# A change to a kernel

A Trainium2 kernel in raw Bass. Each change is traced through the code before it is run; then its result is given, and at the end why.

## The inputs

From the reference program:

~~~python
kernel_name = 'mk_decoder_postln_d1_seqx_r8_873c4c'
~~~

The reference program's inputs, by name, type and shape:

~~~text
x: float32 [16, 64, 256]
ctx_2048: float32 [16, 64, 256]
L0_attn_w_qc: float32 [256, 128]
L0_attn_w_qup: float32 [128, 2048]
L0_attn_w_kv_b: float32 [256, 128]
L0_attn_w_z_b: float32 [256, 128]
L0_attn_bias_b: float32 [32, 128]
L0_attn_w_k: float32 [256, 128]
L0_attn_w_v: float32 [256, 128]
L0_attn_wi_kv: float32 [256, 64]
L0_attn_wi_z: float32 [256, 64]
L0_attn_bias_i: float32 [32, 64]
L0_attn_w_dq: float32 [256, 64]
L0_attn_w_iuq: float32 [64, 256]
L0_attn_w_w: float32 [256, 4]
L0_attn_q_norm_w: float32 [128]
L0_attn_k_norm_w: float32 [128]
L0_attn_sink_logit: float32 [16]
L0_attn_group_w: float32 [4, 512, 64]
L0_attn_final_w: float32 [256, 256]
L0_xattn_decay: float32 [1, 16, 1]
L0_ffn_gate_w: float32 [8, 256]
L0_ffn_w1: float32 [8, 352, 256]
L0_ffn_w2: float32 [8, 256, 176]
L0_ffn_shared_gate_up_w: float32 [1408, 256]
L0_ffn_shared_down_w: float32 [256, 704]
L0_ffn_shared_gate_w: float32 [1, 256]
~~~

## The kernel

This version passes the check below. Parts that the changes do not touch are left out, as marked.

~~~python
from contextlib import ExitStack
import concourse.bass as bass
from concourse import mybir
F32 = mybir.dt.float32
F32R = mybir.dt.float32r
BF16 = mybir.dt.bfloat16
U32 = mybir.dt.uint32
ALU = mybir.AluOpType
ACT = mybir.ActivationFunctionType
AX_X = mybir.AxisListType.X
P = 128
BATCH, SEQ, HID = 16, 64, 256
TOK = BATCH * SEQ
TILES = TOK // P
KH = HID // P
HEADS, D, ROT = 16, 128, 64
HALF = HEADS // 2
UNITS = 2 * TILES
GROUPS, GDIM = 4, 64
BLK = 32
EXPERTS, I_MOE, I_SH = 8, 176, 704
MOE_ROWS = EXPERTS * I_MOE
FT = -(-(MOE_ROWS + I_SH) // P)
GATES = EXPERTS + 1
CHUNK = 512
TPC = CHUNK // P
LAG = 2
WB = 4
# ... lines 29 to 31 left out
def build(nc, x, xT, ctxT, w_qc, w_qup, w_kv, w_z, biasT, w_k, w_v, knw, qnw, sink, gw, fw, decay,
          gates, wffn, cosT, sinT, mask, ident, late, sel, iota, out):
    with ExitStack() as ctx:
# ... lines 35 to 38 left out
        def sem(name):
            return ctx.enter_context(nc.semaphore(name))
        ps_q = psum("ps_q", [P, 1024])
        ps_t = psum("ps_t", [P, 1024])
        ps_s = psum("ps_s", [P, 1024])
        ps_p = psum("ps_p", [P, 512])
        ps_o = psum("ps_o", [P, 512])
# ... lines 46 to 67 left out
        id_sb = sb("id_sb", [P, P])
# ... lines 69 to 71 left out
        sel_sb = sb("sel_sb", [3 * GATES, FT * P], BF16)
# ... lines 73 to 121 left out
        x1p = sb("x1p", [P, 2, HID])
        x1 = sb("x1", [P, 2, HID])
        x2p = sb("x2p", [P, 2, HID])
        x2 = sb("x2", [P, 2, HID])
# ... lines 126 to 131 left out
        x2T = ctx_sb
        x2T_hi = sb("x2T_hi", [P, KH, TOK], F32R)
        x2T_lo = sb("x2T_lo", [P, KH, TOK], F32R)
        lgT = sb("lgT", [GATES, CHUNK])
        lg = sb("lg", [P, TPC, GATES])
        lmax = sb("lmax", [P, TPC])
        ex = sb("ex", [P, TPC, GATES])
        top = sb("top", [P, TPC, 8])
        topi = sb("topi", [P, TPC, 8], U32)
        topf = sb("topf", [P, TPC, 2])
        pick = sb("pick", [P, 2, TPC, EXPERTS])
        den = sb("den", [P, TPC])
        cw = sb("cw", [P, TPC, GATES])
        cres = sb("cres", [P, 2, TPC, GATES])
        cparts = sb("cparts", [P, TPC, 3, GATES], BF16)
        cT = z_sb[0:3 * GATES].rearrange("p b m -> p (b m)").bitcast(BF16).rearrange("p (c n) -> p c n", c=2)
        w_raw = w_raws[:].rearrange("p (b n) -> p b n", b=WB)
        w_hi = whi_buf[:].rearrange("p (b n) -> p b n", b=WB)
        w_lo = wlo_buf[:].rearrange("p (b n) -> p b n", b=WB)
        act_g = q_a[:].rearrange("p u h d -> p u (h d)")
        act_c = q_b[:].rearrange("p u h d -> p u (h d)")
        h_sb = s_sb[:].rearrange("p u h j -> p u (h j)")
# ... lines 154 to 160 stand in the diff
        y_out = qs[:].rearrange("p u h d -> p (u h d)").rearrange("p (t n) -> p t n", n=HID)
        ld = {n: sem("ld_" + n) for n in ("wqc", "wk", "wv", "wc", "gw", "fw", "x", "norm", "rope",
                                           "mask", "id", "ctx", "decay", "late", "gates", "route", "bias")}
        ld_xT = [sem("ld_xT0"), sem("ld_xT1")]
        ld_wqup = [sem("ld_wqup0"), sem("ld_wqup1")]
        ld_w = [sem(f"ld_w{i}") for i in range(WB)]
        s_const, s_table = sem("s_const"), sem("s_table")
        s_qc_mm, s_v_mm, s_k_mm, s_c_mm = sem("s_qc_mm"), sem("s_v_mm"), sem("s_k_mm"), sem("s_c_mm")
        s_qc_hi, s_qc_lo, s_v_hi, s_v_lo = sem("s_qc_hi"), sem("s_qc_lo"), sem("s_v_hi"), sem("s_v_lo")
        s_wqup_hi, s_gw_hi, s_gw_lo = sem("s_wqup_hi"), sem("s_gw_hi"), sem("s_gw_lo")
        s_k_sq, s_k_ss, s_k_r, s_k_dve, s_k_t, s_kT = (sem("s_k_sq"), sem("s_k_ss"), sem("s_k_r"), sem("s_k_dve"),
                                                      sem("s_k_t"), sem("s_kT"))
        s_z, s_z_exp, s_c_act, s_skv_r, s_skv_mm = (sem("s_z"), sem("s_z_exp"), sem("s_c_act"),
                                                   sem("s_skv_r"), sem("s_skv_mm"))
        s_skv = sem("s_skv")
        s_kvx, s_scan, s_r_t, s_r1 = sem("s_kvx"), sem("s_scan"), sem("s_r_t"), sem("s_r1")
        s_q_mm, s_qs, s_q_sq, s_rope, s_q_ss, s_q_r = (sem("s_q_mm"), sem("s_qs"), sem("s_q_sq"), sem("s_rope"),
                                                      sem("s_q_ss"), sem("s_q_r"))
        s_rot, s_qT_t, s_qT, s_s_mm, s_s1, s_mask, s_max, s_sub = (sem("s_rot"), sem("s_qT_t"), sem("s_qT"),
                                                                  sem("s_s_mm"), sem("s_s1"), sem("s_mask"),
                                                                  sem("s_max"), sem("s_sub"))
        s_exp, s_l, s_norm, s_pT_t, s_pT, s_pv = (sem("s_exp"), sem("s_l"), sem("s_norm"), sem("s_pT_t"),
                                                 sem("s_pT"), sem("s_pv"))
        s_vg_mm, s_vg_tok = sem("s_vg_mm"), sem("s_vg_tok")
        s_vg = [sem("s_vg0"), sem("s_vg1")]
        s_oT, s_fin = sem("s_oT"), sem("s_fin")
        s_x1p, s_ln1, s_rs1, s_ln2, s_rs2, s_x2, s_x2_t, s_x2T, s_x2hi, s_x2lo = (
            sem("s_x1p"), sem("s_ln1"), sem("s_rs1"), sem("s_ln2"), sem("s_rs2"), sem("s_x2"), sem("s_x2_t"),
            sem("s_x2T"), sem("s_x2hi"), sem("s_x2lo"))
        s_lnc = sem("s_lnc")
        s_wqup_lo0, s_wqup_lo1 = sem("s_wqup_lo0"), sem("s_wqup_lo1")
        s_first, s_idb = sem("s_first"), sem("s_idb")
        s_pool, s_scan_in, s_skv_ss, s_mx, s_l0 = (sem("s_pool"), sem("s_scan_in"), sem("s_skv_ss"), sem("s_mx"),
                                                  sem("s_l0"))
        s_lg_mm, s_lgT, s_lg_t, s_lg, s_lsub, s_lexp, s_rt, s_cw, s_c_t, s_cT = (
            sem("s_lg_mm"), sem("s_lgT"), sem("s_lg_t"), sem("s_lg"), sem("s_lsub"), sem("s_lexp"), sem("s_rt"),
            sem("s_cw"), sem("s_c_t"), sem("s_cT"))
        s_whi, s_wlo, s_g_mm, s_u_mm, s_cb, s_silu, s_gc, s_h, s_hhi, s_hlo, s_dn = (
# ... lines 199 to 212 stand in the diff
            def load(dst, src, s):
                sp.dma_start(dst, src).then_inc(s, 16)
            def store(t):
                sp.wait_ge(s_yo, t + 1)
                sp.dma_start(out[tok(t)], y_out[:, t]).then_inc(s_st, 16)
            load(wqc_sb[:], w_qc.rearrange("(k p) n -> p k n", p=P), ld["wqc"])
            for c in range(2):
                cols = slice(c * 512, (c + 1) * 512)
                load(xT_sb[:, :, cols], xT[:, cols].rearrange("(k p) n -> p k n", p=P), ld_xT[c])
            load(wk_sb[:], w_k.rearrange("(k p) n -> p k n", p=P), ld["wk"])
            for i in range(2):
                load(wqup_sb[:, i * 1024:(i + 1) * 1024], w_qup[:, i * 1024:(i + 1) * 1024], ld_wqup[i])
            load(wv_sb[:], w_v.rearrange("(k p) n -> p k n", p=P), ld["wv"])
            load(wkv_sb[:], w_kv.rearrange("(k p) n -> p k n", p=P), ld["wc"])
            load(wz_sb[:], w_z.rearrange("(k p) n -> p k n", p=P), ld["wc"])
            load(ctx_sb[:], ctxT.rearrange("(k p) n -> p k n", p=P), ld["ctx"])
            load(gw_sb[:], gw.rearrange("p (a h o) -> p a h o", a=2, h=HALF), ld["gw"])
            load(fw_sb[:], fw.rearrange("(k p) n -> p k n", p=P), ld["fw"])
            load(x_sb[:], x.rearrange("(t p) n -> p t n", p=P), ld["x"])
            load(late_sb[:], late, ld["late"])
# ... lines 233 to 238 stand in the diff
                    sp.wait_ge(s_pv, 2 * (t - 1))
                for b in range(2):
# ... lines 241 to 254 stand in the diff
                store(t)
            sp.wait_ge(s_st, 16 * TILES)
        @block.scalar
        def _(act):
            def load(dst, src, s):
                act.dma_start(dst, src).then_inc(s, 16)
            load(decay_sb[:], decay, ld["decay"])
            load(id_sb[:], ident, ld["id"])
            load(cos_sb[:], cosT, ld["rope"])
            load(sin_sb[:], sinT, ld["rope"])
            load(knw_sb[:], knw, ld["norm"])
            load(qnw_sb[:], qnw, ld["norm"])
            load(mask_sb[:], mask, ld["mask"])
            load(sink_sb[:], sink, ld["mask"])
            load(bias_sb[:], biasT, ld["bias"])
            def wqup_half(i):
                cols = slice(i * 1024, (i + 1) * 1024)
                act.wait_ge(ld_wqup[i], 16)
                nc.scalar.copy(wqup_hi[:, cols], wqup_sb[:, cols]).then_inc(s_wqup_hi, 1)
# ... lines 274 to 277 left out
            nc.scalar.copy(qc_hi[:], ps_q[:]).then_inc(s_qc_hi, 1)
            wqup_half(1)
            act.wait_ge(ld["id"], 16)
            nc.scalar.copy(idb_sb[:], id_sb[:]).then_inc(s_idb, 1)
            act.wait_ge(s_k_mm, 1)
            act.wait_ge(s_table, 1)
            for t in range(TILES):
                if t >= 2:
                    act.wait_ge(s_k_ss, t - 1)
                nc.scalar.activation(junk[:, t % 2], ps_s[:, t * D:(t + 1) * D], ACT.Square,
                                     accum_out=k_ss[:, t:t + 1]).then_inc(s_k_ss, 1)
            def evac_q(u):
# ... lines 290 to 292 left out
                nc.scalar.copy(qs[:, u % 2], ps_q[:].rearrange("p (h d) -> p h d", d=D)).then_inc(s_qs, 1)
            def square_q(u):
                if u >= 2:
                    act.wait_ge(s_q_r, u - 1)
                for h in range(HALF):
                    c = TILES + HALF * u + h
                    act.wait_ge(s_k_ss if c < TILES + 2 else s_q_ss, c - 1 if c < TILES + 2 else c - 1 - TILES)
                    nc.scalar.activation(junk[:, c % 2], ps_q[:, h * D:(h + 1) * D], ACT.Square,
                                         accum_out=q_ss[:, u % 2, h:h + 1]).then_inc(s_q_ss, 1)
            def evac_qT(u):
# ... lines 303 to 305 left out
                nc.scalar.copy(qT[:, u % 2], ps_t[:]).then_inc(s_qT, 1)
            def evac_r(i):
                k, half = i // 2, i % 2
                act.wait_ge(s_r_t, i + 1)
                nc.scalar.activation(r1[:, half * 4:half * 4 + 4, k * P:(k + 1) * P],
                                     ps_p[:].rearrange("p (t d) -> p t d", d=P), ACT.Identity,
# ... lines 312 to 316 left out
            def evac_pT(u):
# ... lines 318 to 320 left out
                nc.scalar.copy(pT[:, u % 2], ps_p[:]).then_inc(s_pT, 1)
            def evac_vg(t):
# ... lines 323 to 325 left out
                nc.scalar.copy(vg_tok[:, t % 2], ps_t[:].rearrange("p (a h o) -> p a h o", a=2, o=GDIM)) \
                    .then_inc(s_vg_tok, 1)
            def evac_x2(t, ps):
                act.wait_ge(s_x2_t, t + 1)
                src = ps[:, 0:HID].rearrange("p (k n) -> p k n", k=KH)
                nc.scalar.copy(x2T[:, :, tok(t)], src).then_inc(s_x2T, 1)
                nc.scalar.copy(x2T_hi[:, :, tok(t)], src).then_inc(s_x2hi, 1)
            def route_copy(c, ps):
                act.wait_ge(s_lg_mm, c + 1)
                if c:
                    act.wait_ge(s_lg_t, c)
                nc.scalar.copy(lgT[:], ps[0:GATES, :]).then_inc(s_lgT, 1)
            def route_exp(c):
                act.wait_ge(s_lsub, c + 1)
                nc.scalar.activation(ex[:], lg[:], ACT.Exp).then_inc(s_lexp, 1)
# ... lines 341 to 346 stand in the diff
            nc.scalar.copy(v_hi[:], ps_t[:]).then_inc(s_v_hi, 1)
            act.wait_ge(ld["gw"], 16)
            nc.scalar.copy(gw_hi[:], gw_sb[:]).then_inc(s_gw_hi, 1)
            evac_qT(0)
            act.wait_ge(s_k_t, 1)
            nc.scalar.copy(kT[:], ps_s[:]).then_inc(s_kT, 1)
# ... lines 353 to 356 left out
            for n in range(UNITS):
                if 0 < n < UNITS - 1:
                    evac_q(n + 1)
                if n >= LAG:
                    evac_pT(n - LAG)
                if n:
                    evac_qT(n)
                if n == 13:
                    route_copy(0, ps_p)
# ... lines 366 to 369 left out
                if n >= 6 and n % 2 == 0:
                    evac_x2((n - 6) // 2, ps_p)
                if n == 0:
                    evac_q(1)
                if n + 1 < UNITS:
# ... lines 375 to 391 stand in the diff
                if j >= 2:
                    act.wait_ge(s_gc, j - 1)
                if j == 1:
                    evac_pT(UNITS - 1)
# ... lines 396 to 407 stand in the diff
                    route_copy(1, ps_o)
                if j == 11:
                    route_exp(1)
                if j == 15:
                    route_cT(1, ps_o)
        @block.tensor
        def _(pe):
            mm = nc.tensor.matmul
            def three(dst, w, a, first_, last_):
                (wh, wl), (ah, al) = w, a
                mm(dst, wh, ah, start=first_, stop=False)
                mm(dst, wl, ah, start=False, stop=False)
                return mm(dst, wh, al, start=False, stop=last_)
            pe.wait_ge(s_first, 1)
            for i in range(2):
                mm(ps_o[:], first_sb[:, 0:P], first_sb[:, 0:512], start=True, stop=True)
            pe.wait_ge(ld["wqc"], 16)
            for c in range(2):
                pe.wait_ge(ld_xT[c], 16)
                for k in range(KH):
                    i = mm(ps_q[:, c * 512:(c + 1) * 512], wqc_sb[:, k], xT_sb[:, k, c * 512:(c + 1) * 512],
# ... lines 429 to 431 left out
            for t in range(TILES):
                for k in range(KH):
                    i = mm(ps_s[:, tok(t)], xT_sb[:, k, tok(t)], wk_sb[:, k], start=k == 0, stop=k == KH - 1)
            i.then_inc(s_k_mm, 1)
            def values():
                pe.wait_ge(ld["wv"], 16)
                for c in range(2):
                    for k in range(KH):
                        i = mm(ps_t[:, c * 512:(c + 1) * 512], wv_sb[:, k], xT_sb[:, k, c * 512:(c + 1) * 512],
# ... lines 441 to 485 left out
            def q_mm(u):
                t, hf = u // 2, u % 2
                pe.wait_ge(s_wqup_hi, hf + 1)
                pe.wait_ge((s_wqup_lo0, s_wqup_lo1)[hf], 1)
# ... lines 490 to 495 left out
                for c in range(2):
                    cols = slice(hf * 1024 + c * 512, hf * 1024 + (c + 1) * 512)
# ... lines 498 to 500 left out
            def q_turn(u):
# ... lines 502 to 504 left out
                if u >= 1:
                    pe.wait_ge(s_qT, u)
# ... lines 507 to 512 left out
            def scores(u):
                pe.wait_ge(s_qT, u + 1)
# ... lines 515 to 527 left out
            def p_turn(u):
                if u == 0:
                    pe.wait_ge(s_r1, 4)
                pe.wait_ge(s_norm, u + 1)
                for p in range(4):
                    i = nc.tensor.transpose(ps_p[:, p * P:(p + 1) * P],
                                            s_sb[:, u % 2, 2 * p:2 * p + 2].rearrange("p a j -> p (a j)"), id_sb[:])
                i.then_inc(s_pT_t, 1)
            def pv(u):
                t, hf = u // 2, u % 2
                pe.wait_ge(s_pT, u + 1)
                if u == 0:
                    pe.wait_ge(s_r1, 4)
                    pe.wait_ge(s_const, 1)
                if hf == 0:
                    pe.wait_ge(s_vg[t % 2], 64 * (t // 2 + 1))
                    if t:
                        pe.wait_ge(s_x1p, t)
                for g in range(2):
                    for p in range(2):
                        i = mm(ps_o[:, (2 * hf + g) * P:(2 * hf + g + 1) * P], vg[:, t % 2, 4 * hf + 2 * g + p].rearrange("p b o -> p (b o)"),
                               pT[:, u % 2, (2 * g + p) * P:(2 * g + p + 1) * P], start=p == 0, stop=p == 1)
                i.then_inc(s_pv, 1)
            def vg_mm(t):
                pe.wait_ge(s_qT, 2 * t + 1)
# ... lines 553 to 555 left out
                for a in range(2):
                    cols = (gw_hi[:, a], gw_lo[:, a])
                    i = three(ps_t[:, a * 512:(a + 1) * 512], (v_hi[:, tok(t)], v_lo[:, tok(t)]), cols, True, True)
                i.then_inc(s_vg_mm, 1)
            def final(t):
                pe.wait_ge(s_oT, 4 * (t + 1))
                for k in range(KH):
                    mm(ps_o[:, 0:HID], oT[:, t % 2, k], fw_sb[:, k], start=k == 0, stop=False)
                if t == 0:
                    pe.wait_ge(ld["late"], 16)
                mm(ps_o[:, 0:HID], late_sb[:, tok(t)], sgf[:], start=False, stop=True).then_inc(s_fin, 1)
# ... lines 567 to 571 left out
            def logits(c, ps):
                pe.wait_ge(s_x2T, TPC * (c + 1))
# ... lines 574 to 583 left out
            def weights_turn(c, ps):
                pe.wait_ge(s_cw, c + 1)
                for t in range(TPC):
                    i = nc.tensor.transpose(ps[:].bitcast(BF16)[0:3 * GATES, tok(t)],
                                            cparts[:, t].rearrange("p a g -> p (a g)"), idb_sb[:])
                i.then_inc(s_c_t, 1)
# ... lines 590 to 595 left out
            for n in range(UNITS):
                if 0 < n < UNITS - 1:
                    q_mm(n + 1)
                if n >= 4 and n % 2 == 0:
                    final((n - 4) // 2)
                if n == 2:
                    block_step(4)
                if n >= LAG:
# ... lines 604 to 607 left out
                    p_turn(n - LAG)
                if n:
                    q_turn(n)
                if n == 13:
                    pe.wait_ge(s_pT, n - 1)
                    pe.wait_ge(ld["gates"], 16)
                    logits(0, ps_p)
                if n >= LAG:
                    pv(n - LAG)
                if n >= 6 and n % 2 == 0:
                    x2_turn((n - 6) // 2, ps_p)
                if n % 2 == 0:
                    vg_mm(n // 2)
                scores(n)
                if n == 13:
                    logits_turn(0, ps_p)
                if n < 2:
                    scan_turn(2 * n)
# ... lines 626 to 641 stand in the diff
                    pe.wait_ge(s_x2lo, TPC)
                if j == FT:
                    pe.wait_ge(s_x2lo, TILES)
# ... lines 645 to 666 stand in the diff
                pe.wait_ge(s_hlo, j + 1)
# ... lines 668 to 699 stand in the diff
                if j in X2_LATE:
                    pe.wait_ge(s_x1p, TILES)
                    pe.wait_ge(s_x2hi, X2_LATE[j])
                    x2_turn(X2_LATE[j], ps_o)
                if j == 8:
                    pe.wait_ge(s_x2hi, 8)
                    logits(1, ps_o)
                if j == 9:
                    logits_turn(1, ps_o)
                if j == 15:
# ... lines 710 to 716 stand in the diff
        def _(pool):
            cnt = [0]
            def link(i):
                cnt[0] += 1
                i.then_inc(s_pool, 1)
                pool.wait_ge(s_pool, cnt[0])
            def power(dst, src, scale, eps, rows=P):
                link(nc.gpsimd.tensor_scalar(dst, src, scale, eps, ALU.mult, ALU.add))
                return nc.gpsimd.tensor_tensor(dst, dst, nhalf[0:rows, 0:dst.shape[-1]], ALU.pow)
# ... lines 726 to 733 left out
            pool.wait_ge(s_wqup_hi, 2)
            nc.gpsimd.tensor_tensor(wqup_lo[:, 1024:2048], wqup_sb[:, 1024:2048],
                                    wqup_hi[:, 1024:2048].bitcast(F32), ALU.subtract).then_inc(s_wqup_lo1, 1)
            pool.wait_ge(s_k_ss, TILES)
# ... lines 738 to 743 left out
            def rot(u):
                pool.wait_ge(s_rope, u + 1)
                nc.gpsimd.tensor_tensor(qs[:, u % 2, :, 0:ROT], q_a[:, u % 2], q_b[:, u % 2], ALU.add) \
                    .then_inc(s_rot, 1)
            def sub_max(u):
                hs = slice((u % 2) * HALF, (u % 2 + 1) * HALF)
# ... lines 750 to 760 left out
            def ln_power(rs, mv, t, wait, done):
                pool.wait_ge(wait, t + 1)
                link(nc.gpsimd.tensor_scalar(rs[:, t % 2:t % 2 + 1], mv[:, t % 2, 1:2], 1.0, LN_EPS,
                                             ALU.mult, ALU.add))
                nc.gpsimd.tensor_tensor(rs[:, t % 2:t % 2 + 1], rs[:, t % 2:t % 2 + 1], nhalf[:, 0:1], ALU.pow) \
# ... lines 766 to 772 stand in the diff
            nc.gpsimd.tensor_tensor(gw_lo[:], gw_sb[:], gw_hi[:].bitcast(F32), ALU.subtract).then_inc(s_gw_lo, 1)
            for n in range(UNITS):
                r_q(n)
                if n >= 1:
                    sub_max(n - 1)
                if n >= 5 and n % 2 == 1:
                    ln_power(rs2, mv2, (n - 5) // 2, s_ln2, s_rs2)
                if n >= 4 and n % 2 == 0:
                    ln_power(rs1, mv1, (n - 4) // 2, s_ln1, s_rs1)
                if n + 1 < UNITS:
# ... lines 783 to 794 stand in the diff
                if j >= 1 and j + WB - 2 < NIT:
                    low_w(j + WB - 2)
                for k, power_, rs, mv, a, b in ((0, 6, rs1, mv1, s_ln1, s_rs1), (1, 6, rs2, mv2, s_ln2, s_rs2),
                                                (3, 7, rs1, mv1, s_ln1, s_rs1), (4, 7, rs2, mv2, s_ln2, s_rs2)):
                    if j == k:
                        ln_power(rs, mv, power_, a, b)
                if FT + 2 <= j < FT + 2 + TPC:
                    ln_power(rs3, mv3, j - FT - 2, s_ln3, s_rs3)
            for t in range(TPC):
                ln_power(rs3, mv3, TPC + t, s_ln3, s_rs3)
        @block.vector
        def _(dve):
            tt = nc.vector.tensor_tensor
            dve.wait_ge(s_wqup_hi, 1)
            tt(wqup_lo[:, 0:1024], wqup_sb[:, 0:1024], wqup_hi[:, 0:1024].bitcast(F32), ALU.subtract) \
                .then_inc(s_wqup_lo0, 1)
            dve.wait_ge(s_qc_hi, 1)
            tt(qc_lo[:], ps_q[:], qc_hi[:].bitcast(F32), ALU.subtract).then_inc(s_qc_lo, 1)
            def scan(k):
# ... lines 814 to 816 left out
                nc.vector.tensor_tensor_scan(rT[:, k], dk[:, k], kvx[:, k], 0.0, ALU.mult, ALU.add) \
                    .then_inc(s_scan, 1)
            def block_norm():
                dve.wait_ge(s_skv_mm, 1)
                nc.vector.tensor_copy(skv_t[:], ps_o[0:BATCH, 0:P]).then_inc(s_z, 1)
                dve.wait_ge(s_z, 8)
                tt(skv_sq[:], skv_t[:], skv_t[:], ALU.mult).then_inc(s_z, 1)
                dve.wait_ge(s_z, 9)
                nc.vector.tensor_reduce(skv_ss[:], skv_sq[:], AX_X, ALU.add).then_inc(s_skv_ss, 1)
# ... lines 826 to 828 left out
            def block_copy(i, dst, src, done):
                dve.wait_ge(s_skv_mm, i)
                nc.vector.tensor_copy(dst, src).then_inc(done, 1)
# ... lines 832 to 858 left out
            def sums(u):
# ... lines 860 to 862 left out
                nc.vector.tensor_reduce(l_sb[:, u % 2], s_sb[:, u % 2], AX_X, ALU.add).then_inc(s_l0, 1)
                dve.wait_ge(s_l0, 2 * u + 1)
                tt(l_sb[:, u % 2], l_sb[:, u % 2], sk_sb[:, u % 2], ALU.add).then_inc(s_l0, 1)
# ... lines 866 to 876 left out
            def ln_a(t):
                p = t % 2
                dve.wait_ge(s_fin, t + 1)
                tt(x1p[:, p], ps_o[:, 0:HID], x_sb[:, t], ALU.add).then_inc(s_x1p, 1)
                dve.wait_ge(s_x1p, t + 1)
                nc.vector.bn_stats(st1[:, p], x1p[:, p]).then_inc(s_lnc, 1)
                dve.wait_ge(s_lnc, 4 * t + 1)
                nc.vector.bn_aggr(mv1[:, p], st1[:, p]).then_inc(s_ln1, 1)
            def ln_b(t):
# ... lines 886 to 891 left out
                tt(x2p[:, p], x1[:, p], r1[:, t], ALU.mult).then_inc(s_lnc, 1)
                dve.wait_ge(s_lnc, 4 * t + 3)
                nc.vector.bn_stats(st2[:, p], x2p[:, p]).then_inc(s_lnc, 1)
# ... lines 895 to 904 left out
            def x2_lo(t):
                dve.wait_ge(s_x2hi, t + 1)
                dve.wait_ge(s_x2T, t + 1)
                tt(x2T_lo[:, :, tok(t)], x2T[:, :, tok(t)], x2T_hi[:, :, tok(t)].bitcast(F32), ALU.subtract) \
# ... lines 909 to 914 left out
            def route_a(c, ps):
                dve.wait_ge(s_lg_t, c + 1)
                nc.vector.tensor_copy(lg[:], ps[:, 0:TPC * GATES].rearrange("p (t g) -> p t g", g=GATES)) \
                    .then_inc(s_lg, 1)
                dve.wait_ge(s_lg, c + 1)
                link(nc.vector.tensor_reduce(lmax[:], lg[:, :, 0:EXPERTS], AX_X, ALU.max))
                tt(lg[:, :, 0:EXPERTS], lg[:, :, 0:EXPERTS], bc(lmax[:].unsqueeze(2), [P, TPC, EXPERTS]),
                   ALU.subtract)
                nc.vector.tensor_scalar(lg[:, :, EXPERTS:], lg[:, :, EXPERTS:], -1.0, None, ALU.mult) \
                    .then_inc(s_lsub, 1)
            def route_b(c):
                dve.wait_ge(s_lexp, c + 1)
                for t in range(TPC):
                    i = nc.vector.max(top[:, t], ex[:, t, 0:EXPERTS])
                link(i)
                for t in range(TPC):
                    i = nc.vector.max_index(topi[:, t], top[:, t], ex[:, t, 0:EXPERTS])
                link(i)
                link(nc.vector.tensor_copy(topf[:], topi[:, :, 0:2]))
                for r in range(2):
# ... lines 935 to 940 stand in the diff
                link(nc.vector.reciprocal(den[:], den[:]))
            def route_c(c):
                tt(cw[:, :, 0:EXPERTS], pick[:, 0], bc(den[:].unsqueeze(2), [P, TPC, EXPERTS]), ALU.mult)
                link(nc.vector.tensor_scalar(ex[:, :, EXPERTS:], ex[:, :, EXPERTS:], 1.0, None, ALU.add))
                link(nc.vector.reciprocal(cw[:, :, EXPERTS:], ex[:, :, EXPERTS:]))
                if c:
                    dve.wait_ge(s_c_t, c)
                link(nc.vector.tensor_copy(cparts[:, :, 0], cw[:]))
                link(tt(cres[:, 0], cw[:], cparts[:, :, 0], ALU.subtract))
                link(nc.vector.tensor_copy(cparts[:, :, 1], cres[:, 0]))
                link(tt(cres[:, 1], cres[:, 0], cparts[:, :, 1], ALU.subtract))
                nc.vector.tensor_copy(cparts[:, :, 2], cres[:, 1]).then_inc(s_cw, 1)
# ... lines 953 to 957 left out
            for t in range(TILES):
                i = nc.vector.scalar_tensor_tensor(k_n[:, t], ps_s[:, tok(t)], k_r[:, t:t + 1], knw_sb[:],
# ... lines 960 to 962 left out
            tt(k_a[:], k_n[:, :, 0:ROT], bc(cos_sb[:].unsqueeze(1), [P, TILES, ROT]), ALU.mult).then_inc(s_k_dve, 1)
            tt(k_b[:, :, 0:h], k_n[:, :, h:ROT], bc(sin_sb[:, 0:h].unsqueeze(1), [P, TILES, h]), ALU.mult) \
                .then_inc(s_k_dve, 1)
            tt(k_b[:, :, h:ROT], k_n[:, :, 0:h], bc(sin_sb[:, h:ROT].unsqueeze(1), [P, TILES, h]), ALU.mult) \
                .then_inc(s_k_dve, 1)
            dve.wait_ge(s_k_dve, 5)
            tt(k_n[:, :, 0:ROT], k_a[:], k_b[:], ALU.add).then_inc(s_k_dve, 1)
            dve.wait_ge(s_k_dve, 6)
            tt(k_n[:], k_n[:], bc(qnw_sb[:].unsqueeze(1), [P, TILES, D]), ALU.mult).then_inc(s_k_dve, 1)
            dve.wait_ge(s_v_hi, 1)
            tt(v_lo[:], ps_t[:], v_hi[:].bitcast(F32), ALU.subtract).then_inc(s_v_lo, 1)
            dve.wait_ge(s_c_mm, 2)
            dve.wait_ge(ld["bias"], 16)
            zp = ps_o[:].rearrange("p (b m) -> p b m", m=BLK)
            cp = ps_p[:].rearrange("p (b m) -> p b m", m=BLK)
            tt(z_sb[:], zp, bc(bias_sb[:].unsqueeze(1), [P, BATCH, BLK]), ALU.add).then_inc(s_z, 1)
# ... lines 979 to 981 left out
            tt(z_sb[:], z_sb[:], bc(z_max[:].unsqueeze(2), [P, BATCH, BLK]), ALU.subtract).then_inc(s_z, 1)
            dve.wait_ge(s_z_exp, 1)
            nc.vector.tensor_reduce(z_sum[:], z_sb[:], AX_X, ALU.add).then_inc(s_z, 1)
            dve.wait_ge(s_z, 4)
            tt(z_sb[:], z_sb[:], cp, ALU.mult).then_inc(s_z, 1)
            nc.vector.reciprocal(z_sum[:], z_sum[:]).then_inc(s_z, 1)
            dve.wait_ge(s_z, 6)
            nc.vector.tensor_reduce(c_num[:], z_sb[:], AX_X, ALU.add).then_inc(s_z, 1)
            dve.wait_ge(s_z, 7)
            tt(c_sb[:], c_num[:], z_sum[:], ALU.mult).then_inc(s_skv, 1)
            dve.wait_ge(ld["mask"], 32)
            for n in range(UNITS):
                if n < 2:
                    scan(n)
                if n == 2:
# ... lines 997 to 1004 stand in the diff
                    turn_o((n - 3) // 2)
                if n >= 5 and n % 2 == 1:
                    ln_c((n - 5) // 2)
                if n >= 7 and n % 2 == 1:
                    x2_lo((n - 7) // 2)
# ... lines 1010 to 1020 stand in the diff
                if n == 1:
                    block_copy(3, sg_sb[:], ps_o[0:BATCH, 0:HID], s_skv)
                    block_copy(4, sgT[:], ps_o[:, 0:KH * BATCH].rearrange("p (k b) -> p k b", k=KH), s_skv)
                if n >= 3 and n % 2 == 1:
                    if n == 3:
                        dve.wait_ge(ld["x"], 16)
                        dve.wait_ge(s_r1, 4)
                    ln_a((n - 3) // 2)
            sums(UNITS - 1)
            def y_evac(c):
# ... lines 1031 to 1054 stand in the diff
                dve.wait_ge(s_cb, j + 1)
                tt(act_c[:, j % 2], act_g[:, j % 2], ps_p[:], ALU.mult).then_inc(s_gc, 1)
                dve.wait_ge(s_gc, j + 1)
                dve.wait_ge(s_u_mm, j + 1)
                if j >= 2:
                    dve.wait_ge(s_hhi, j - 1)
                else:
                    dve.wait_ge(s_pT_t, UNITS - LAG + j + 1)
                tt(h_sb[:, j % 2], act_c[:, j % 2], ps_t[:, (j % 2) * CHUNK:(j % 2 + 1) * CHUNK], ALU.mult) \
                    .then_inc(s_h, 1)
                dve.wait_ge(s_hhi, j + 1)
                if j >= 2:
                    dve.wait_ge(s_dn, j - 1)
                tt(h_lo[:, j % 2], h_sb[:, j % 2], h_hi[:, j % 2].bitcast(F32), ALU.subtract).then_inc(s_hlo, 1)
# ... lines 1069 to 1078 left out
                    ln_c(7)
                if j - 1 in X2_LATE:
                    x2_lo(X2_LATE[j - 1])
                if j == 9:
                    route_a(1, ps_o)
# ... lines 1084 to 1096 stand in the diff
                if t:
                    ln_y_b(TPC + t - 1)
            ln_y_b(TILES - 1)
def _constants(np):
    f = np.float32
# ... lines 1102 to 1105 left out
    rows = np.arange(FT * P)
# ... lines 1107 to 1118 left out
def kernel(**inputs):
# ... lines 1120 to 1123 left out
    x = a["x"].reshape(TOK, HID)
# ... lines 1125 to 1128 left out
    fill = np.zeros((FT * P - MOE_ROWS - I_SH, HID), np.float32)
    w1, gu = a["ffn_w1"], a["ffn_shared_gate_up_w"]
    wg = np.concatenate([w1[:, :I_MOE].reshape(MOE_ROWS, HID), gu[:I_SH], fill])
# ... lines 1132 to 1134 left out
    wffn = np.concatenate([up.reshape(FT, P, KH * 2 * P), wd.reshape(FT, P, HID)], 2)
# ... lines 1136 to 1154 left out
~~~

## The check

Each version is built for the chip and then run in the instruction-level simulator with its race detector on. The run must end, and the outputs must be finite and agree with the reference within bounds. A version can fail by a data race, a semaphore race, a deadlock, NaN or inf, wrong values, a read of memory that it has not written, or a refusal by the build. The simulator fills memory that was never written with NaN and refuses most reads of bytes that still belong to an earlier tile.

## Change 1, to the kernel above

~~~diff
--- before.py
+++ after.py
@@ -154,7 +154,6 @@
         h_hi = qc_hi[:].rearrange("p (u n) -> p u n", u=2)
         h_lo = qc_lo[:].rearrange("p (u n) -> p u n", u=2)
         yT = xT_sb[:, :, 0:CHUNK]
-        y_sb = x1p
         st3 = sb("st3", [P, 2, 6])
         mv3 = sb("mv3", [P, 2, 2])
         rs3 = sb("rs3", [P, 2])
@@ -199,14 +198,19 @@
             sem("s_whi"), sem("s_wlo"), sem("s_g_mm"), sem("s_u_mm"), sem("s_cb"), sem("s_silu"), sem("s_gc"),
             sem("s_h"), sem("s_hhi"), sem("s_hlo"), sem("s_dn"))
         s_y3 = sem("s_y3")
-        s_yT, s_y_t, s_y, s_ln3, s_rs3, s_yo, s_st = (sem("s_yT"), sem("s_y_t"), sem("s_y"), sem("s_ln3"),
+        s_yT, s_y_t, s_ln3, s_rs3, s_yo, s_st = (sem("s_yT"), sem("s_y_t"), sem("s_ln3"),
                                                      sem("s_rs3"), sem("s_yo"), sem("s_st"))
         NIT = 2 * FT
-        X2_LATE = {2: 5, 3: 6, 6: 7}
+        W_EARLY = {12: 0, 14: 1, 15: 2}
+        X2_LATE = {3: 5, 4: 6, 7: 7}
         def bc(ap, shape):
             return ap.to_broadcast(shape)
         def tok(t):
             return slice(t * P, (t + 1) * P)
+        def y_ps(n):
+            if n < TPC:
+                return ps_o[:, 0:HID]
+            return (ps_q, ps_t)[(n - TPC) // 2][:, (n % 2) * CHUNK:(n % 2) * CHUNK + HID]
         block = ctx.enter_context(nc.Block())
         @block.sync
         def _(sp):
@@ -233,6 +237,11 @@
             load(gates_sb[:], gates.rearrange("(k p) n -> p k n", p=P), ld["gates"])
             load(sel_sb[:], sel, ld["route"])
             load(iota_sb[:], iota, ld["route"])
+            sp.wait_ge(s_wqup_hi, 2)
+            sp.wait_ge(s_wqup_lo0, 1)
+            sp.wait_ge(s_wqup_lo1, 1)
+            for j in range(WB):
+                load(w_raw[:, (j - 1) % WB], wffn[j], ld_w[j % WB])
             for t in range(TILES):
                 sp.wait_ge(s_vg_tok, t + 1)
                 if t >= 2:
@@ -241,14 +250,10 @@
                     for par in range(2):
                         sp.dma_start(vg[par * 64:par * 64 + 64, t % 2, :, b], vg_tok[b * 64:b * 64 + 64, t % 2, par]) \
                           .then_inc(s_vg[t % 2], 16)
-            sp.wait_ge(s_wqup_hi, 2)
-            sp.wait_ge(s_wqup_lo0, 1)
-            sp.wait_ge(s_wqup_lo1, 1)
-            for j in range(NIT):
-                if j >= WB:
-                    sp.wait_ge(s_whi, j - WB + 1)
-                    sp.wait_ge(s_wlo, j - WB + 1)
-                load(w_raw[:, j % WB], wffn[j % FT], ld_w[j % WB])
+            for j in range(WB, NIT):
+                sp.wait_ge(s_whi, j - WB + 1)
+                sp.wait_ge(s_wlo, j - WB + 1)
+                load(w_raw[:, (j - 1) % WB], wffn[j % FT], ld_w[j % WB])
                 if FT + 10 <= j < FT + 10 + TPC:
                     store(j - FT - 10)
             for t in range(TPC, TILES):
@@ -341,6 +346,11 @@
             def route_cT(c, ps):
                 act.wait_ge(s_c_t, c + 1)
                 nc.scalar.copy(cT[:, c], ps[:].bitcast(BF16)[0:3 * GATES, 0:CHUNK]).then_inc(s_cT, 1)
+            def split_w(j):
+                act.wait_ge(ld_w[j % WB], 16 * (j // WB + 1))
+                if j >= WB:
+                    act.wait_ge(s_dn, j - WB + 1)
+                nc.scalar.copy(w_hi[:, (j - 1) % WB], w_raw[:, (j - 1) % WB]).then_inc(s_whi, 1)
             evac_q(0)
             square_q(0)
             act.wait_ge(s_v_mm, 1)
@@ -375,17 +385,12 @@
                     square_q(n + 1)
                 if n % 2 == 0:
                     evac_vg(n // 2)
+                if n in W_EARLY:
+                    split_w(W_EARLY[n])
                 if n < 2:
                     evac_r(2 * n)
                     evac_r(2 * n + 1)
-            def split_w(j):
-                act.wait_ge(ld_w[j % WB], 16 * (j // WB + 1))
-                if j >= WB:
-                    act.wait_ge(s_dn, j - WB + 1)
-                nc.scalar.copy(w_hi[:, j % WB], w_raw[:, j % WB]).then_inc(s_whi, 1)
-            for j in range(WB - 1):
-                split_w(j)
-            route_cT(0, ps_q)
+            route_cT(0, ps_p)
             evac_pT(UNITS - 2)
             exp(UNITS - 1)
             for j in range(NIT):
@@ -396,12 +401,14 @@
                 act.wait_ge(s_g_mm, j + 1)
                 nc.scalar.activation(act_g[:, j % 2], ps_q[:, (j % 2) * CHUNK:(j % 2 + 1) * CHUNK], ACT.Silu) \
                     .then_inc(s_silu, 1)
-                if j >= 1 and j + WB - 2 < NIT:
+                if j >= 1 and j + WB - 2 < NIT and j != 12:
                     split_w(j + WB - 2)
                 act.wait_ge(s_h, j + 1)
                 if j >= 2:
                     act.wait_ge(s_dn, j - 1)
                 nc.scalar.copy(h_hi[:, j % 2], h_sb[:, j % 2]).then_inc(s_hhi, 1)
+                if j == 12:
+                    split_w(j + WB - 2)
                 if j in X2_LATE:
                     evac_x2(X2_LATE[j], ps_o)
                 if j == 8:
@@ -626,16 +633,22 @@
                     block_step(2 * n)
                     scan_turn(2 * n + 1)
                     block_step(2 * n + 1)
-            final(TILES - 2)
+            weights_turn(0, ps_p)
             pe.wait_ge(s_qs, UNITS)
             pe.wait_ge(s_q_ss, UNITS * HALF)
-            weights_turn(0, ps_q)
-            p_turn(UNITS - 2)
+            def spread(j):
+                c, f = j // FT, j % FT
+                pe.wait_ge(s_cT, c + 1)
+                if j >= 1:
+                    pe.wait_ge(s_gc, j)
+                if j < LAG:
+                    pe.wait_ge(s_pT, UNITS - LAG + j + 1)
+                mm(ps_p[:], sel_sb[:, tok(f)], cT[:, c], start=True, stop=True).then_inc(s_cb, 1)
             def up(j):
                 c, f = j // FT, j % FT
                 toks = slice(c * CHUNK, (c + 1) * CHUNK)
                 if j == 0:
-                    pe.wait_ge(s_cT, 1)
+                    pe.wait_ge(s_qT, UNITS)
                 pe.wait_ge(s_whi, j + 1)
                 pe.wait_ge(s_wlo, j + 1)
                 if j == 0:
@@ -645,22 +658,16 @@
                 if j >= 2:
                     pe.wait_ge(s_silu, j - 1)
                 for s, ps, done in ((0, ps_q, s_g_mm), (1, ps_t, s_u_mm)):
+                    if s and j >= 2:
+                        spread(j)
                     dst = ps[:, (j % 2) * CHUNK:(j % 2 + 1) * CHUNK]
                     if s and j >= 2:
                         pe.wait_ge(s_h, j - 1)
                     for k in range(KH):
                         cols = slice(k * HID + s * P, k * HID + (s + 1) * P)
-                        i = three(dst, (w_hi[:, j % WB, cols], w_lo[:, j % WB, cols]),
+                        i = three(dst, (w_hi[:, (j - 1) % WB, cols], w_lo[:, (j - 1) % WB, cols]),
                                   (x2T_hi[:, k, toks], x2T_lo[:, k, toks]), k == 0, k == KH - 1)
                     i.then_inc(done, 1)
-            def spread(j):
-                c, f = j // FT, j % FT
-                pe.wait_ge(s_cT, c + 1)
-                if j >= 1:
-                    pe.wait_ge(s_gc, j)
-                if j < LAG:
-                    pe.wait_ge(s_pT, UNITS - LAG + j + 1)
-                mm(ps_p[:], sel_sb[:, tok(f)], cT[:, c], start=True, stop=True).then_inc(s_cb, 1)
             def down(j):
                 c, f = j // FT, j % FT
                 pe.wait_ge(s_hhi, j + 1)
@@ -668,32 +675,37 @@
                 if j == 0:
                     pe.wait_ge(s_s1, 2 * UNITS)
                 if j == FT:
-                    pe.wait_ge(s_yT, KH)
+                    pe.wait_ge(s_yT, 2)
                 for k in range(KH):
                     cols = slice(2 * HID + k * P, 2 * HID + (k + 1) * P)
-                    i = three(ps_s[:, k * CHUNK:(k + 1) * CHUNK], (w_hi[:, j % WB, cols], w_lo[:, j % WB, cols]),
+                    i = three(ps_s[:, k * CHUNK:(k + 1) * CHUNK], (w_hi[:, (j - 1) % WB, cols], w_lo[:, (j - 1) % WB, cols]),
                               (h_hi[:, j % 2], h_lo[:, j % 2]), f == 0, f == FT - 1)
                 i.then_inc(s_dn, 1)
             def y_turn(c, t):
                 n = c * TPC + t
-                pe.wait_ge(s_yT, KH * (c + 1))
-                if n >= 1:
-                    pe.wait_ge(s_y, n)
+                pe.wait_ge(s_yT, 2 * c + t // 2 + 1)
+                if c == 0 and t >= 1:
+                    pe.wait_ge(s_yo, n)
                 for k in range(KH):
-                    i = nc.tensor.transpose(ps_o[:, k * P:(k + 1) * P], yT[:, k, tok(t)], id_sb[:])
+                    i = nc.tensor.transpose(y_ps(n)[:, k * P:(k + 1) * P], yT[:, k, tok(t)], id_sb[:])
                 i.then_inc(s_y_t, 1)
             pe.wait_ge(ld["route"], 32)
             for j in range(NIT):
                 up(j)
                 if j == 0:
-                    pv(UNITS - 2)
+                    pe.wait_ge(s_cT, 1)
+                    p_turn(UNITS - 2)
+                    final(TILES - 2)
                 if j == 1:
                     pe.wait_ge(s_gc, 1)
                     p_turn(UNITS - 1)
                     down(0)
                     pv(UNITS - 1)
-                spread(j)
-                if j >= 2:
+                if j < 2:
+                    spread(j)
+                    if j == 0:
+                        pv(UNITS - 2)
+                elif j < NIT - 2:
                     down(j - 1)
                 if j == 2:
                     final(TILES - 1)
@@ -710,7 +722,8 @@
                     weights_turn(1, ps_o)
                 if FT + 2 <= j < FT + 2 + TPC:
                     y_turn(0, j - FT - 2)
-            down(NIT - 1)
+            for j in range(NIT - 3, NIT):
+                down(j)
             for t in range(TPC):
                 y_turn(1, t)
         @block.gpsimd
@@ -766,7 +779,7 @@
                     .then_inc(done, 1)
             def low_w(j):
                 pool.wait_ge(s_whi, j + 1)
-                nc.gpsimd.tensor_tensor(w_lo[:, j % WB], w_raw[:, j % WB], w_hi[:, j % WB].bitcast(F32),
+                nc.gpsimd.tensor_tensor(w_lo[:, (j - 1) % WB], w_raw[:, (j - 1) % WB], w_hi[:, (j - 1) % WB].bitcast(F32),
                                         ALU.subtract).then_inc(s_wlo, 1)
             rot(0)
             pool.wait_ge(s_gw_hi, 1)
@@ -783,12 +796,14 @@
                     rot(n + 1)
                 if n >= 1:
                     norm(n - 1)
+                if n == 13:
+                    low_w(0)
+                if n == 15:
+                    low_w(1)
                 if n == 0:
                     pool.wait_ge(s_skv_ss, 1)
                     power(skv_r[:], skv_ss[:], 1.0 / D, RMS_EPS, BATCH).then_inc(s_skv_r, 1)
-            low_w(0)
             sub_max(UNITS - 1)
-            low_w(1)
             norm(UNITS - 1)
             low_w(2)
             for j in range(NIT):
@@ -935,6 +950,7 @@
                     i = tt(pick[:, r], bc(iota_sb[:].unsqueeze(1), [P, TPC, EXPERTS]),
                            bc(topf[:, :, r:r + 1], [P, TPC, EXPERTS]), ALU.is_equal)
                 link(i)
+            def route_weights(c):
                 link(tt(pick[:, 0], pick[:, 0], pick[:, 1], ALU.add))
                 link(tt(pick[:, 0], pick[:, 0], ex[:, :, 0:EXPERTS], ALU.mult))
                 link(nc.vector.tensor_reduce(den[:], pick[:, 0], AX_X, ALU.add))
@@ -997,8 +1013,8 @@
                     block_copy(5, sgf[:], ps_o[0:BATCH, 0:HID], s_const)
                 if n + 1 < UNITS:
                     rope(n + 1)
-                if n == 13:
-                    route_a(0, ps_p)
+                else:
+                    route_c(0)
                 if n >= 1:
                     sums(n - 1)
                 if n >= 3 and n % 2 == 1:
@@ -1010,11 +1026,13 @@
                 if n == 14:
                     dve.wait_ge(ld["route"], 32)
                     route_b(0)
-                if n == 15:
-                    route_c(0)
                 if n >= 4 and n % 2 == 0:
                     ln_b((n - 4) // 2)
                 scale(n)
+                if n == 13:
+                    route_a(0, ps_p)
+                if n == 14:
+                    route_weights(0)
                 if n == 0:
                     block_norm()
                     block_copy(2, skvT[:], ps_o[:, 0:BATCH], s_skv)
@@ -1031,24 +1049,24 @@
                 dve.wait_ge(s_dn, FT * (c + 1))
                 if c:
                     dve.wait_ge(s_y_t, TPC)
-                for k in range(KH):
-                    tt(yT[:, k], ps_s[:, k * CHUNK:(k + 1) * CHUNK], x2T[:, k, c * CHUNK:(c + 1) * CHUNK],
-                       ALU.add).then_inc(s_yT, 1)
+                for i in range(2):
+                    toks = slice(i * 2 * P, (i + 1) * 2 * P)
+                    ally = slice(c * CHUNK + i * 2 * P, c * CHUNK + (i + 1) * 2 * P)
+                    tt(yT[:, :, toks], ps_s[:].rearrange("p (k n) -> p k n", k=KH)[:, :, toks],
+                       x2T[:, :, ally], ALU.add).then_inc(s_yT, 1)
             def ln_y_a(n):
                 p = n % 2
                 dve.wait_ge(s_y_t, n + 1)
                 if n >= 2:
                     dve.wait_ge(s_yo, n - 1)
-                nc.vector.tensor_copy(y_sb[:, p], ps_o[:, 0:HID]).then_inc(s_y, 1)
-                dve.wait_ge(s_y, n + 1)
-                nc.vector.bn_stats(st3[:, p], y_sb[:, p]).then_inc(s_y3, 1)
+                nc.vector.bn_stats(st3[:, p], y_ps(n)).then_inc(s_y3, 1)
                 dve.wait_ge(s_y3, n + 1)
                 nc.vector.bn_aggr(mv3[:, p], st3[:, p]).then_inc(s_ln3, 1)
             def ln_y_b(n):
                 p = n % 2
                 dve.wait_ge(s_rs3, n + 1)
                 dve.wait_ge(s_ln3, n + 1)
-                nc.vector.tensor_scalar(y_out[:, n], y_sb[:, p], mv3[:, p, 0:1], rs3[:, p:p + 1],
+                nc.vector.tensor_scalar(y_out[:, n], y_ps(n), mv3[:, p, 0:1], rs3[:, p:p + 1],
                                         ALU.subtract, ALU.mult).then_inc(s_yo, 1)
             for j in range(NIT):
                 dve.wait_ge(s_silu, j + 1)
@@ -1084,13 +1102,15 @@
                 if j == 12:
                     route_b(1)
                 if j == 13:
+                    route_weights(1)
+                if j == 14:
                     route_c(1)
                 if j == FT:
                     y_evac(0)
+                if FT + 3 <= j < FT + 3 + TPC:
+                    ln_y_b(j - FT - 3)
                 if FT + 2 <= j < FT + 2 + TPC:
                     ln_y_a(j - FT - 2)
-                if FT + 3 <= j < FT + 3 + TPC:
-                    ln_y_b(j - FT - 3)
             y_evac(1)
             for t in range(TPC):
                 ln_y_a(TPC + t)
~~~

### Trace

1. The diff in order:
- `y_sb` is dropped. `s_y` goes; `W_EARLY` is added and `X2_LATE` becomes {3:5, 4:6, 7:7}. `y_ps(n)` gives ps_o for n<4, then halves of ps_q and ps_t.
- SP: the first four `w_raw` loads move before the vg loop. Slot becomes `(j-1) % WB`; `ld_w` index is unchanged.
- ACT: `split_w` moves up, with tiles 0,1,2 at n=12,14,15. `route_cT(0)` reads ps_p. `split_w(14)` follows `h_hi` at j=12.
- PE: `weights_turn(0, ps_p)` comes first; `p_turn(14)`, `final(6)` and `pv(14)` move into j=0. `spread` sits inside `up` for j>=2. `down(31..33)` run after the loop; `y_turn` waits change.
- Pool: `low_w(0)`, `low_w(1)` at n=13, 15.
- DVE: `route_b` is split; `route_a(0)` follows `scale(13)`, `route_c(0)` opens n=15. `y_evac` goes by token halves; statistics read PSUM.

2. Constants: MOE_ROWS=1408, plus 704 is 2112, so FT=17 and NIT=34. One w slot is 768 columns (512 up, 256 down), so four are 3072. Tile 0 uses slot 3 (columns 2304..3071), tile 1 slot 0 (0..767), tile 2 slot 1 (768..1535), tile 3 slot 2.

3. Do the early `w_hi`/`w_lo` writes hit `wqup_hi`/`wqup_lo`, still read by `q_mm`? The alias lines are left out; the SP waits suggest overlays. wqup has 2048 columns, so slot 3 at n=12 lies beyond it. At n=14 ACT calls `evac_q(15)` first; it copies the product of `q_mm(15)` (its wait is left out), and matmuls complete in order, as the Trainium skill's TensorE page states. Then tiles 1 and 2 find wqup unused. Pool's `low_w(1)` waits `s_whi` 2, hence the same point. The raw loads keep all three `s_wqup_*` waits, and none of those producers needs the vg loop, so SP does not stall there.

4. Ring reuse: load(j) waits `s_whi`, `s_wlo` at j-3, covering tile j-4, which had slot (j-5)%4 = (j-1)%4. `ld_w[j % WB]` gets one load per trip and waits 16*(j//4+1). `split_w(j)` waits `s_dn` j-3, so down(j-4) is done. All readers use the new slot: split_w, up, down, low_w. Closed.

5. ps_p around `weights_turn(0)`: PE has passed `pv(13)`, with `pe.wait_ge(s_pT, u + 1)` at 14, so p_turn(13) is evacuated. It waits `s_cw` 1, from `route_c(0)` at the start of DVE n=15, which needs no later PE work. The bf16 view has 1024 columns and uses 512. `p_turn(14)` follows `pe.wait_ge(s_cT, 1)`, so the copy is done.

6. Is j=0 a cycle? up(0) waits `s_qT` 16, whi 1 (ACT n=12), wlo 1 (Pool n=13), x2lo 4 (DVE n=13). p_turn(14) waits norm(14), fed by sums(14) at DVE n=15. final(6) then frees ln_a(6), and spread(0) waits `s_pT` 15, which ACT supplies after route_cT. pv(14) waits `s_x1p` 7 from ln_a(6). DVE's sums(15) follows, then norm(15), needed by p_turn(15) at j=1, and low_w(2), on PE first needed by up(2). At j=1 p_turn(15) waits `s_gc` 1, so the spread(0) data are read; spread(1) waits `s_pT` 16. No cycle.

7. ps_q and ps_t at up(0): `s_qs` 16 and `s_q_ss` 128 precede it; `s_qT` 16 frees ps_t. Later halves are guarded by `s_silu` j-1 and `s_h` j-1.

8. `spread(j)` inside up for j>=2 waits `s_gc` j, raised in DVE trip j-1. That trip needs spread(j-1) and gate j-1, already issued, and earlier DVE work needs at most down(j-4) and up(j-2). At j=2, spread(1) was issued at j=1. The ps_p read is ordered by `s_gc`.

9. Tail: j=31 issues down(30); j=32 and 33 issue none. split_w(33) needs `s_dn` 30, given by down(29). h_hi(32) needs 31, given by down(30). spread(33) needs `s_gc` 33 from DVE trip 32, after h_lo(31), which needs 30. h_hi(33) and h_lo(33) need 32, from down(31) after the loop, and nothing down(31) waits for needs them. down(33) then finds `s_hlo` 34. Slots 2, 3, 0 remain live. Closed.

10. `X2_LATE`: x2_turn(5), (6), (7) all move later. j=3 waits `s_x1p` 8, fed by final(7) at j=2. ACT evacuates tile 5 at j=3, before x2_turn(6) at j=4 needs `s_x2hi` 6; tile 7 is done at ACT j=7, before logits(1) at 8. DVE x2_lo comes at 4, 5, 8, each one trip later; up(17) waits for 8. The wait inside `ln_c(7)` for tile 5's x2 slot is left out, but x2_turn(5) precedes up(4) on PE.

11. `route_a(0)` after scale(13): can p_turn(12) at PE n=14 overwrite ps_p first? Its `s_norm` 13 comes from sums(12), which now precedes route_a, so that wait no longer protects the read. final(5) waits turn_o(5), also earlier. The lines ahead of `p_turn(n - LAG)` under `if n >= LAG` are left out; a wait on `s_lg` could stand there and its presence cannot be shown. This stays the open risk. ACT's `route_exp(0)` call is left out too; at n=14 it closes, since DVE finishes route_a without it.

12. Split routing: `route_b` ends with `link(i)`; route_weights links each step and route_c begins after its last link. For c=1 they are at j=12, 13, 14, before `weights_turn(1)` at PE j=15, whose wait `s_cw` 2 needs only DVE trip 14.

13. y, first chunk: y_evac(0) in DVE trip 17 waits `s_dn` 17, given by down(16) at j=17. It increments `s_yT` twice, each for 256 tokens of both k. y_turn t waits t//2+1, matching the halves; down(17) waits 2. ps_s is read across two banks, which the Trainium skill's advanced details allow. y_turn(0,1) at j=20 waits `s_yo` 1: DVE trip 20 now calls ln_y_b(0) before ln_y_a(1), so no cycle; Pool trip 19 gave rs3. The swapped order is exactly what that wait needs.

14. y, second chunk: tiles 4..7 use four separate banks, so DVE reads one while PE writes another. `s_yT` 3 comes after the DVE loop, hence after the last silu (`s_silu` 34) and the last ps_t read. yT is overwritten only after `s_y_t` 4. ln_y_a(6) waits `s_yo` 5, issued at t=1. bn_stats and tensor_scalar each take one fp32 PSUM tensor and write SBUF, legal for VectorE. `s_y_t` orders the read after both transposes.

15. Weighing: ring, tail, PSUM reuse and y order close on printed waits. The riskiest access is route_a's ps_p read against p_turn(12), where the deciding lines are left out. No printed line shows a failure; the second riskiest, y_turn reusing ps_o, closes on `pe.wait_ge(s_yo, n)`. The forecast is a pass, with a data race as the alternative.

Verdict before the run: it passes the check (chance of passing: 74 in 100).

### Result

The version passed the check.

## Why change 1 passed

A near version failed with a data race:

~~~text
PsumBankConflict: PSUM bank conflict (core 0): PE WRITE(ps_o) and the earlier DVE READ(ps_o) both use PSUM bank 7, partitions 0-31, and nothing orders them: the earlier instruction is DVE instruction #415 and engine PE is only synchronized with DVE instructions through #414.
Prior Instruction I-4297 : DVE BNStats wait:S[s_y_t]>=1 out=[dt.float32@st3_set:[[12, 128], [1, 6]]] in=[dt.float32@ps_o_set:[[512, 128], [1, 256]]]  update:S[s_y3]++1
[cut]
~~~

From that version to this one (the hunks that bear on the fault; 16 others are left out):

~~~diff
--- before.py
+++ after.py
@@ -208,6 +209,7 @@
             return slice(t * P, (t + 1) * P)
         def y_ps(n):
-            ps, i = (ps_o, n % 2) if n < TPC else (ps_q, n - TPC)
-            return ps[:, i * HID:(i + 1) * HID]
+            if n < TPC:
+                return ps_o[:, 0:HID]
+            return (ps_q, ps_t)[(n - TPC) // 2][:, (n % 2) * CHUNK:(n % 2) * CHUNK + HID]
         block = ctx.enter_context(nc.Block())
         @block.sync
@@ -684,6 +685,6 @@
                 n = c * TPC + t
                 pe.wait_ge(s_yT, 2 * c + t // 2 + 1)
-                if c == 0 and t >= 2:
-                    pe.wait_ge(s_yo, n - 1)
+                if c == 0 and t >= 1:
+                    pe.wait_ge(s_yo, n)
                 for k in range(KH):
                     i = nc.tensor.transpose(y_ps(n)[:, k * P:(k + 1) * P], yT[:, k, tok(t)], id_sb[:])
@@ -1093,11 +1103,13 @@
                     route_b(1)
                 if j == 13:
+                    route_weights(1)
+                if j == 14:
                     route_c(1)
                 if j == FT:
                     y_evac(0)
+                if FT + 3 <= j < FT + 3 + TPC:
+                    ln_y_b(j - FT - 3)
                 if FT + 2 <= j < FT + 2 + TPC:
                     ln_y_a(j - FT - 2)
-                if FT + 3 <= j < FT + 3 + TPC:
-                    ln_y_b(j - FT - 3)
             y_evac(1)
             for t in range(TPC):
~~~

The place most likely to break is the reuse of ps_o by the first four y tiles. `bn_stats` and the final `tensor_scalar` now read PSUM directly, so tile n occupies its bank until `s_yo` reaches n+1. The passing `y_turn` has `if c == 0 and t >= 1:` with `pe.wait_ge(s_yo, n)`, so tile 1 is written only after tile 0 was normalised.

The near version alternated halves, `(ps_o, n % 2)`, and waited only from `t >= 2`. 512 fp32 columns are one 2 KiB bank, so both halves share it. The message names the first tile's `BNStats` (`s_y_t>=1`) in bank 7 and a PE write that nothing orders after it; that write is likely a transpose of tile 1. The deciding rule, in the message and on the skill's PSUM page, is that engines must be ordered by bank and quadrant, not by address.

The stricter wait also needs the DVE order changed: in trip 20 `ln_y_b(0)` must precede `ln_y_a(1)`, which waits `s_y_t` 2. The old order would block (not run). Tiles 4 to 7 have a bank each; the near version packed two to a bank of ps_q without such a wait (that part not run).

In the kernel before the change, `tensor_copy` into `y_sb` and the wait on `s_y` freed ps_o.

On a chip. No chip run of this version is shown, and a pass in the simulator leaves that open.

The trace in hindsight. The forecast was right. Steps 13 and 14 decided it: `s_yo` 1 before tile 1 at j=20, `ln_y_b(0)` ahead of `ln_y_a(1)`, and four separate banks for tiles 4 to 7. The recount finds two slips, neither of which changes the outcome. Step 1 lists `pv(14)` among the calls that move into j=0, but the old code already had it under `if j == 0:`; it only moved behind `spread(0)`. Step 8 says that earlier DVE work needs at most `down(j-4)` and `up(j-2)`, but `y_evac(0)` in DVE trip 17 waits `s_dn` 17, so at j=19 that work needs `down(16)`, and the x2, route and y calls need their own PE turns; `down(16)` is issued at j=17, so no cycle follows. Step 15 named the `s_yo` wait only as second riskiest. Step 11 rested on left-out lines for `route_a(0)` against `p_turn(12)`; the pass shows that no race was reported there, without showing which line orders it. Step 3 rested on unprinted aliases and step 10 on the body of `ln_c`; no fault was reported in either.

To carry over. When a change drops the copy to SBUF and lets VectorE read matmul or transpose results in PSUM through later steps, check that the next PE write into the same bank, even at other columns, waits for the last such read. Then check that the reader's program order can reach that release before it waits for the next tile.
